# Vector engine schedule of the per-batch message-run and node-result stage in the GNN kernel: finer step waits, with result writing interleaved

A Trainium2 kernel in raw Bass, reviewed for correctness before it was run.

## The reference

~~~python
import numpy as np
import jax
import jax.numpy as jnp
def _softmax(x, axis=-1):
    return jax.nn.softmax(x, axis=axis)
def _gelu(x):
    return jax.nn.gelu(x, approximate=True)
def _silu(x):
    return jax.nn.silu(x)
def _sigmoid(x):
    return jax.nn.sigmoid(x)
def _layernorm(x, axis=-1, eps=1e-05):
    m = jnp.mean(x, axis=axis, keepdims=True)
    v = jnp.var(x, axis=axis, keepdims=True)
    return (x - m) / jnp.sqrt(v + eps)
def _scatter_add(tgt, idx, src, axis=0):
    return tgt.at[idx].add(src)
def _segment_sum(src, seg, n):
    return jax.ops.segment_sum(src, seg, n)
kernel_name = 'mk_gnn_resnorm_d1_gnn_r64_3a7596'
def setup_inputs(seed: int=0):
    np.random.seed(seed)
    _w = jnp.asarray
    def _rec_inputs():
        import jax
        import jax.numpy as jnp
        _gk = jax.random.key(seed)
        x = -0.0005121 + 1.001 * jax.random.normal(jax.random.fold_in(_gk, 1), (100000, 32), jnp.float32)
        _s = jax.random.randint(jax.random.fold_in(_gk, 2), (12500,), 0, 100000, jnp.int32)
        _d = jax.random.randint(jax.random.fold_in(_gk, 3), (12500,), 0, 100000, jnp.int32)
        _loop = jnp.arange(100000, dtype=jnp.int32)
        src = jnp.concatenate([_s, _d, _loop])
        dst = jnp.concatenate([_d, _s, _loop])
        _o = jnp.argsort(dst, stable=True)
        src = src[_o]
        dst = dst[_o]
        edge_attr_4 = 0.000398945 + 1.00003 * jax.random.normal(jax.random.fold_in(_gk, 11), (1700000, 4), jnp.float32)
        return (x, src, dst, edge_attr_4)
    x, src, dst, edge_attr_4 = _rec_inputs()
    def _L0_gnn_setup():
        import jax, jax.numpy as jnp
        import numpy as np
        N_NODES = 100000
        N_EDGES = 25000
        IN_DIM = 32
        HID = 64
        OUT_DIM = 32
        EDGE_DIM = 4
        key = jax.random.key(seed)
        ks = jax.random.split(key, 12)
        x = jax.random.normal(ks[0], (N_NODES, IN_DIM), dtype=jnp.float32)
        edge_index = jax.random.randint(ks[1], (2, N_EDGES), 0, N_NODES, dtype=jnp.int32)
        edge_attr = jax.random.normal(ks[2], (N_EDGES, EDGE_DIM), dtype=jnp.float32)
        def lin(k, fan_in, fan_out):
            kw, kb = jax.random.split(k)
            bound = 1.0 / np.sqrt(fan_in)
            W = jax.random.uniform(kw, (fan_in, fan_out), minval=-bound, maxval=bound, dtype=jnp.float32)
            b = jax.random.uniform(kb, (fan_out,), minval=-bound, maxval=bound, dtype=jnp.float32)
            return (W, b)
        W1, b1 = lin(ks[3], 2 * IN_DIM, HID)
        W2, b2 = lin(ks[4], HID, 2 * HID)
        W3, b3 = lin(ks[5], 2 * HID, HID)
        W4, b4 = lin(ks[6], HID, OUT_DIM)
        return {'x': x, 'edge_index': edge_index, 'edge_attr': edge_attr, 'W1': W1, 'b1': b1, 'W2': W2, 'b2': b2, 'W3': W3, 'b3': b3, 'W4': W4, 'b4': b4}
    _L0_gnn_all = _L0_gnn_setup()
    _L0_gnn_in = {k: v for k, v in _L0_gnn_all.items() if k in ('W1', 'b1', 'W2', 'b2', 'W3', 'b3', 'W4', 'b4')}
    del _L0_gnn_all
    return {'x': x, 'src': src, 'dst': dst, 'edge_attr_4': edge_attr_4, 'L0_gnn_W1': _L0_gnn_in['W1'], 'L0_gnn_b1': _L0_gnn_in['b1'], 'L0_gnn_W2': _L0_gnn_in['W2'], 'L0_gnn_b2': _L0_gnn_in['b2'], 'L0_gnn_W3': _L0_gnn_in['W3'], 'L0_gnn_b3': _L0_gnn_in['b3'], 'L0_gnn_W4': _L0_gnn_in['W4'], 'L0_gnn_b4': _L0_gnn_in['b4']}
def reference(x, src, dst, edge_attr_4, L0_gnn_W1, L0_gnn_b1, L0_gnn_W2, L0_gnn_b2, L0_gnn_W3, L0_gnn_b3, L0_gnn_W4, L0_gnn_b4):
    import jax
    import jax.numpy as jnp
    def _L0_gnn_ref(x, edge_index, edge_attr, W1, b1, W2, b2, W3, b3, W4, b4):
        import jax, jax.numpy as jnp
        import numpy as np
        N_NODES = 100000
        N_EDGES = 25000
        IN_DIM = 32
        HID = 64
        OUT_DIM = 32
        EDGE_DIM = 4
        j_idx = edge_index[0]
        i_idx = edge_index[1]
        x_j = x[j_idx]
        x_i = x[i_idx]
        msg = jnp.concatenate([x_i, x_j - x_i], axis=-1)
        h = jax.nn.relu(msg @ W1 + b1)
        h = jax.nn.relu(h @ W2 + b2)
        h = jax.nn.relu(h @ W3 + b3)
        m = h @ W4 + b4
        s = jax.ops.segment_sum(m, i_idx, num_segments=N_NODES)
        cnt = jax.ops.segment_sum(jnp.ones((m.shape[0],), m.dtype), i_idx, num_segments=N_NODES)
        return s / jnp.maximum(cnt, 1.0)[:, None]
    edge_index = jnp.stack([src, dst])
    x = _layernorm(x + _L0_gnn_ref(x, edge_index, edge_attr_4, L0_gnn_W1, L0_gnn_b1, L0_gnn_W2, L0_gnn_b2, L0_gnn_W3, L0_gnn_b3, L0_gnn_W4, L0_gnn_b4), axis=-1)
    return x
_drawn_inputs = setup_inputs
def setup_inputs(seed=0):
    import zlib
    import numpy as np
    out = dict(_drawn_inputs(seed))
    spreads = {}
    factors = {'L0_gnn_W1': 3.404, 'L0_gnn_b1': 8.0, 'L0_gnn_W2': 2.729, 'L0_gnn_b2': 4.996}
    for name, (base, spread) in spreads.items():
        noise = np.random.default_rng([zlib.crc32(name.encode()), seed]).standard_normal(out[name].shape)
        drawn = base * np.exp(spread * noise) if base else spread * noise
        out[name] = jnp.asarray(drawn.astype(out[name].dtype))
    for name, factor in factors.items():
        out[name] = (out[name] * factor).astype(out[name].dtype)
    return out
~~~

## The kernel before

This version passed the check below.

Parts that the change does not touch are left out, as marked.

~~~python
import concourse.bass as bass
from concourse import mybir
from contextlib import ExitStack
F32 = mybir.dt.float32
I32 = mybir.dt.int32
ALU = mybir.AluOpType
ACT = mybir.ActivationFunctionType
AX = mybir.AxisListType
P = 128
EPS = 1e-5
NOWHERE = 1 << 20
SRC_BITS = 17
TOP = 8
def wait(eng, sem, value):
    if isinstance(value, int) and value <= 0:
        return
    eng.wait_ge(sem, value)
class Count:
    def __init__(self, eng, sem):
        self.eng, self.sem, self.n = eng, sem, 0
        self.built = 0
    def up(self, instruction):
        instruction.then_inc(self.sem, 1)
        self.n = self.n + 1
        self.built += 1
    def settle(self):
        wait(self.eng, self.sem, self.n)
def gnn_program(nc, x, src, dst, W1, b1, W2, b2, W3, b3, W4, b4, out):
    N, D = x.shape
    E = src.shape[0]
    H1, H2, H3 = W1.shape[1], W2.shape[1], W3.shape[1]
    ROW = D + 1
    assert (2 * D, H1, H2, H3, W4.shape[1]) == (64, 64, 128, 64, 32) and N < 1 << SRC_BITS
    EDGE_COLS = -(-E // P)
    LAST_COLS = E - (P - 1) * EDGE_COLS
    SLOTS = 240
    BATCHES = SLOTS // TOP
    MERGE_STEPS = 2 + 5
    SEARCH_STEPS, RUNS_STEPS, FINISH_STEPS, BLOCK_STEPS = 10, 17, 2, 5
    LAST_STEPS = 9
    TILE_MARKS = 4
    KEY_TOP = 2048 + EDGE_COLS
    NPP = 16
    BLOCK = P * NPP
    FULL = N // BLOCK
    REST = (N - FULL * BLOCK) // NPP
    BLOCKS = FULL + 1
    assert 0 < REST < P and (N - FULL * BLOCK) % NPP == 0
    RING = 7
    BLOCK_TURNS = BLOCKS // RING
    LANDINGS = 4
    EARLY = 1
    PLAIN_TURNS = BLOCK_TURNS - EARLY
    PAIR_TURNS = (BATCHES - EARLY - 3) // 2
    SECTIONS = [("AB" * RING, PLAIN_TURNS), ("AB" * RING + "XS", EARLY), ("XSXSXS", 1), ("XSXS", PAIR_TURNS)]
    UNITS = "".join(pattern * turns for pattern, turns in SECTIONS)
    assert BLOCKS % RING == 0 and UNITS.count("A") == BLOCKS and UNITS.count("X") == BATCHES
    COUNTED = range(len(UNITS))
    TILE_OF = [sum(k in "AX" for k in UNITS[:u + 1]) - 1 for u in COUNTED]
    BLOCK_OF = [UNITS[:u + 1].count("A") - 1 for u in COUNTED]
    BATCH_OF = [UNITS[:u + 1].count("X") - 1 for u in COUNTED]
    ROUND_OF = [b // RING for b in BLOCK_OF]
    BUFFER_OF_BATCH = [0] * EARLY + [(b - EARLY + 1) % 2 for b in range(EARLY, BATCHES)]
    TILE_OF_BATCH = [TILE_OF[u] for u in COUNTED if UNITS[u] == "X"]
    X_AT = [u for u in COUNTED if UNITS[u] == "X"]
    TILE_BUFFER = [BLOCK_OF[u] % RING % 2 if UNITS[u] in "AB" else
                   1 if BATCH_OF[u] < EARLY else (BATCH_OF[u] - EARLY) % 2 for u in COUNTED]
    USERS_BEFORE = [[v for v in range(u) if TILE_BUFFER[v] == TILE_BUFFER[u] and TILE_OF[v] < TILE_OF[u]] for u in COUNTED]
    COPIED_AT = [TILE_OF[before[-1]] + 1 if before else 0 for before in USERS_BEFORE]
    FREE_AT = [before[-1] + 1 if before else 0 for before in USERS_BEFORE]
    NORM_AT = [BLOCK_OF[u] if UNITS[u] == "A" else u - X_AT[EARLY] + BLOCKS
               if 0 <= u - X_AT[EARLY] < 6 else -1 for u in COUNTED]
    SHORT = len(UNITS) - 4
    SQUARE_LAG, ROOT_LAG = 4, 6
    SUM_LAG, RESULT_LAG = 2, 4
    class Step:
# ... lines 77 to 85 left out
        def place(self, numbers, ring, shift=0):
            return numbers[self.ref + shift] % ring
    def run_steps(eng, step):
        start = 0
        for pattern, turns in SECTIONS:
# ... lines 91 to 105 left out
    table = nc.dram_tensor("sums_of_messages", (N, ROW), F32).ap()
# ... lines 107 to 112 left out
    with ExitStack() as ctx:
        def sb(name, shape, dt=F32):
            return ctx.enter_context(nc.sbuf_tensor(name, shape, dt))
        def sem(name):
            return ctx.enter_context(nc.semaphore(name))
# ... lines 118 to 230 left out
        def bank(name):
            return ctx.enter_context(nc.psum_tensor(name, [P, 512], F32))
# ... lines 233 to 293 left out
        WEIGHT_LOADS = 19
        EDGE_LOADS = 9
        SPLIT = (P - 1) // 16 * 16
        DVE_SETS = 10
        EVERY = list(COUNTED)
        def take_way(eng):
            eng.wait_ge(flag_ready, 2)
            return eng.value_load(flag[0:1, 0:1], min_val=0, max_val=1)
        def take_long(eng):
            return eng.value_load(long_flag[0:1, 0:1], min_val=0, max_val=1)
        block = ctx.enter_context(nc.Block())
        @block.sync
        def _(sp):
# ... lines 307 to 314 left out
            def load_block(b, ring):
                wait(sp, y_begun, b - RING + 1)
                if isinstance(b, int) and b == FULL:
                    sp.dma_start(x_in[0:REST, ring, :], x_rest).then_inc(x_loaded[ring], 16)
                else:
                    sp.dma_start(x_in[:, ring, :], x_blocks[b]).then_inc(x_loaded[ring], 16)
            def store_block(b, ring):
                rows = y[:, ring, :, :].rearrange("p c f -> p (c f)")
                wait(sp, result_ready, b + 1)
                if isinstance(b, int) and b == FULL:
                    sp.dma_start(out_rest, rows[0:REST]).then_inc(result_stored[ring], 16)
# ... lines 326 to 342 left out
            with sp.If(way == 0):
                sp.wait_ge(dve_set, DVE_SETS)
                sp.dma_start(table_blocks.rearrange("b p n -> p b n"),
                             zero_rows.unsqueeze(1).to_broadcast([P, FULL, NPP * ROW])).then_inc(table_started, 16)
                sp.dma_start(table_rest, zero_rows[0:REST]).then_inc(table_started, 16)
                sp.wait_ge(table_done, 1)
                def last_block(b):
                    wait(sp, end_stored, b * 16)
                    rest = isinstance(b, int) and b == FULL
                    rows = REST if rest else P
                    sp.dma_start(end_sums[0:rows].rearrange("p c f -> p (c f)"),
                                 table_rest if rest else table_blocks[b]).then_inc(end_loaded, 16)
                    sp.dma_start(end_x[0:rows].rearrange("p c f -> p (c f)"),
                                 x_rest if rest else x_blocks[b]).then_inc(end_loaded, 16)
                    sp.wait_ge(end_ready, b + 1)
                    sp.dma_start(out_rest if rest else out_blocks[b],
# ... lines 359 to 365 left out
        def _(act):
# ... lines 367 to 391 left out
            with act.If(way == 1):
                act.wait_ge(weights_in, 16 * WEIGHT_LOADS)
                act.wait_ge(dve_set, DVE_SETS)
                def act_step(st):
# ... lines 396 to 402 left out
                    if st.has(1) and st.kind(1) in "AX":
                        par = TILE_BUFFER[st.ref + 1]
                        act.wait_ge(transposed, st.of(TILE_OF, 1) + 1)
                        wait(act, h1_done, st.of(FREE_AT, 1))
                        act.activation(xT[:, par, :], t_ps[par][:, :], ACT.Copy).then_inc(xT_ready, 1)
                    if st.has():
                        act.wait_ge(h1_done, u + 1)
                        wait(act, h2_done, (u - 1) * 2)
                        act.activation(h1[:, st.ref % 2, :], h1_ps[:, :], ACT.Relu, bias=b1_sb[:, 0:1]).then_inc(h1_ready, 1)
                    if st.has(-1):
                        for j in range(2):
                            act.wait_ge(h2_done, (u - 1) * 2 + j + 1)
                            wait(act, h3_done, (u - 2) * 2)
                            act.activation(h2[:, (st.ref - 1) % 2, j, :], h2_ps[j][:, :], ACT.Relu,
                                           bias=b2_sb[:, 0:1]).then_inc(h2_ready, 1)
                    if st.has(-2):
                        act.wait_ge(h3_done, (u - 1) * 2)
                        wait(act, msg_done, u - 3)
                        act.activation(h3[:, st.ref % 2, :], h3_ps[:, :], ACT.Relu, bias=b3_sb[:, 0:1]).then_inc(h3_ready, 1)
                    if st.has(-3) and st.kind(-3) in "AB":
# ... lines 423 to 427 left out
                def norm(st):
                    n, ref = st.of(NORM_AT), NORM_AT[st.ref]
                    if 0 <= ref - SQUARE_LAG < BLOCKS:
                        b, r = n - SQUARE_LAG, (ref - SQUARE_LAG) % RING
                        act.wait_ge(y_ready, b + 1)
                        wait(act, square_summed, b if r == 0 else b - 1)
                        act.activation(square[:, r % 2, :, :], y[:, r, :, :], ACT.Square).then_inc(square_ready, 1)
                    if 0 <= ref - ROOT_LAG < BLOCKS:
# ... lines 436 to 439 left out
                def slot_root(batch):
                    act.wait_ge(slot_sums_ready, batch + 1)
                    act.activation(slot_std[:, bass.ds(batch * TOP, TOP)], slot_square_sum[:, bass.ds(batch * TOP, TOP)],
                                   ACT.Sqrt, bias=eps[:, 0:1], scale=1.0 / D).then_inc(slot_std_ready, 1)
                act.wait_ge(transposed, 1)
                act.activation(xT[:, 0, :], t_ps[0][:, :], ACT.Copy).then_inc(xT_ready, 1)
# ... lines 446 to 471 left out
        def _(pe):
# ... lines 473 to 482 left out
            with pe.If(way == 1):
                pe.wait_ge(weights_in, 16 * WEIGHT_LOADS)
                def transposes(st, shift):
                    par = TILE_BUFFER[st.ref + shift]
                    wait(pe, xT_ready, st.of(COPIED_AT, shift))
                    if st.kind(shift) == "X":
                        pe.wait_ge(pair_ready, st.of(BATCH_OF, shift) + 1)
# ... lines 490 to 498 left out
                def pe_step(st):
# ... lines 500 to 502 left out
                    if st.has():
                        par = TILE_BUFFER[st.ref]
                        pe.wait_ge(xT_ready, st.of(TILE_OF) + 1)
                        wait(pe, h1_ready, u)
                        lo, hi, w = {"A": (0, 64, w1_self), "B": (64, P, w1_self), "X": (0, P, w1_pair),
                                     "S": (0, P, w1_slot)}[st.kind()]
                        pe.matmul(h1_ps[:, :], w[lo:hi, :], xT[lo:hi, par, :], start=True, stop=True).then_inc(h1_done, 1)
                    if st.has(-1):
                        pe.wait_ge(h1_ready, u)
                        for j in range(2):
                            wait(pe, h2_ready, (u - 2) * 2 + j + 1)
                            pe.matmul(h2_ps[j][:, :], w2_twice[64 * j:64 * j + 64, :],
                                      h1[64 * j:64 * j + 64, (st.ref - 1) % 2, :], start=True, stop=True).then_inc(h2_done, 1)
                    if st.has(-2):
                        wait(pe, h3_ready, u - 2)
                        for j in range(2):
                            pe.wait_ge(h2_ready, (u - 2) * 2 + j + 1)
                            pe.matmul(h3_ps[64 * j:64 * j + 64, :], w3_sb[:, :], h2[:, st.ref % 2, j, :],
                                      start=True, stop=True).then_inc(h3_done, 1)
                    if st.has(-3):
                        k = st.kind(-3)
                        pe.wait_ge(h3_ready, u - 2)
                        if k == "X":
                            wait(pe, extras_taken, st.of(BATCH_OF, -3))
                        elif k in "AB":
                            wait(pe, self_stored, st.of(BLOCK_OF, -3) * 2 + "AB".index(k))
                        place = self_ps if k in "AB" else extra_ps[:, "XS".index(k) * 256:]
                        for j in range(4):
# ... lines 531 to 539 left out
                pe.matmul(self_ps[:, 0:ROW], equal[:, :], part_sum[:, 0, :], start=True, stop=False)
                pe.matmul(self_ps[:, 0:ROW], equal_last[:, :], part_sum[:, 1, :], start=False, stop=True).then_inc(merged, 1)
            with pe.If(way == 0):
                pe.wait_ge(weights_in, 16 * WEIGHT_LOADS)
# ... lines 544 to 565 left out
        def _(pool):
# ... lines 567 to 595 left out
            def merge_gather(number):
                hold(merge_asked, number)
                pool.indirect_dma_start(table_rows[:, :], None, table[:, :],
                                        bass.IndirectOffsetOnAxis(merge_index[:, 0:1], 0)).then_inc(merge_gathered, 16)
            def merge_scatter(number):
                hold(merge_rows_ready, number)
# ... lines 602 to 606 left out
            with pool.If(way == 1):
# ... lines 608 to 621 left out
                def scatter(turn, i):
                    hold(rows_ready, (turn * 2 + i) * 2 + 2)
                    for s in range(TOP):
                        pool.indirect_dma_start(
                            out[:, :], bass.IndirectOffsetOnAxis(out_now[:, i, s:s + 1], 0), rows_now[:, i, s, :], None,
                            bounds_check=N - 1, oob_is_err=False).then_inc(rows_stored[i], 16)
                for i in range(LANDINGS):
                    gather(0, i)
# ... lines 630 to 669 left out
            with pool.If(way == 0):
                marks.n = marks_before
                hold(table_started, 32)
                def pool_tile(t):
                    hold(merge_asked, t + 1)
                    pool.indirect_dma_start(tile_x[:, 0:D], None, x[:, :],
                                            bass.IndirectOffsetOnAxis(merge_index[:, 0:1], 0)).then_inc(tile_gathered, 16)
                    pool.indirect_dma_start(tile_x[:, D:2 * D], None, x[:, :],
                                            bass.IndirectOffsetOnAxis(merge_src[:, 0:1], 0)).then_inc(tile_gathered, 16)
                    hold(merge_stored, t * 16)
                    merge_gather(t + 1)
# ... lines 681 to 691 left out
        def _(dve):
            steps = Count(dve, dve_steps)
            def merge_start(column, number):
                dve.tensor_scalar(merge_index[:, :], column, float(N - 1), None, ALU.min).then_inc(merge_asked, 1)
                dve.tensor_scalar(dst_diag[:, :], ident[:, :], column, None, ALU.mult).then_inc(diag_ready, 1)
            def merge_equal(column, number):
                dve.wait_ge(dst_spread, number)
# ... lines 699 to 709 left out
            def merge_finish(totals, number):
                dve.wait_ge(merged, number)
                dve.wait_ge(merge_gathered, number * 16)
                steps.settle()
                dve.tensor_tensor(new_rows[:, :], table_rows[:, :], totals, ALU.add).then_inc(merge_rows_ready, 1)
            dve.memset(dst_sb[96:P, LAST_COLS:EDGE_COLS], NOWHERE).then_inc(pads_set, 1)
            dve.memset(nxt_sb[96:P, LAST_COLS - 1:EDGE_COLS], NOWHERE).then_inc(pads_set, 1)
            dve.memset(src_sb[96:P, LAST_COLS:EDGE_COLS], 0).then_inc(pads_set, 1)
            dve.memset(msg[:, :, :], 1.0).then_inc(dve_set, 1)
            dve.memset(same_run[:, :, :], 0.0).then_inc(dve_set, 1)
            dve.memset(run_sum[:, :, :], 0.0).then_inc(dve_set, 1)
            dve.memset(part_sum[:, :, :], 0.0).then_inc(dve_set, 1)
            dve.memset(tile_msg[:, :], 1.0).then_inc(dve_set, 1)
            dve.memset(eps[:, :], EPS).then_inc(dve_set, 1)
# ... lines 724 to 772 left out
            def search(batch):
# ... lines 774 to 790 left out
                dve.tensor_scalar(dst_of_slot[:, bass.ds(batch * TOP + 1, TOP)], slot_dst[:, :],
                                  float(NOWHERE), None, ALU.add).then_inc(slots_found, 1)
            def keep(batch, i):
                dve.wait_ge(batch_gathered[i], (batch - i) * (16 * 2 * TOP // LANDINGS) + 16 * 2 * TOP)
                here = kept[:, bass.ds(batch, 1), :, :].rearrange("p b s f -> p (b s) f")
                dve.tensor_copy(here[:, :, 0:D], gathered[:, i, :, 0:D]).then_inc(batch_kept, 1)
                dve.tensor_tensor(here[:, :, D:2 * D], gathered[:, i, :, D:2 * D], gathered[:, i, :, 0:D],
                                  ALU.subtract).then_inc(batch_kept, 1)
            def stage(batch, ref):
                buf = BUFFER_OF_BATCH[ref]
                last = max([b for b in range(ref) if BUFFER_OF_BATCH[b] == buf], default=None)
                if last is not None:
                    wait(dve, transposed, moved(batch, ref, TILE_OF_BATCH, TILE_OF_BATCH[last] + 1))
                dve.wait_ge(batch_kept, batch * 2 + 2)
                dve.tensor_copy(x_pair[:, buf, :, :].rearrange("p s f -> p (s f)"),
                                kept[:, bass.ds(batch, 1), :, :].rearrange("p b s f -> p (b s f)")).then_inc(pair_ready, 1)
            def moved(batch, ref, numbers, value):
                if isinstance(batch, int):
                    return value
                per_batch = numbers[ref] - numbers[ref - 1]
                return batch * per_batch + (value - ref * per_batch)
            def look_at_runs():
                here, left, right = dst_of_slot[:, 1:SLOTS + 1], dst_of_slot[:, 0:SLOTS], dst_of_slot[:, 2:SLOTS + 2]
                first = dst_of_slot[:, 1:2]
                dve.wait_ge(slots_found, BATCHES)
                steps.up(dve.tensor_tensor(same_run[:, :, 1:TOP + 1], here.rearrange("p (b s) -> p b s", s=TOP),
                                           left.rearrange("p (b s) -> p b s", s=TOP), ALU.is_equal))
                steps.up(dve.tensor_scalar(part_mask[:, 0, :], here, first, None, ALU.is_equal))
                steps.up(dve.tensor_scalar(not_first[:, :], here, first, None, ALU.not_equal))
                steps.up(dve.tensor_scalar(part_mask[:, 1, :], here, last_dst[:, 0:1], None, ALU.is_equal))
                steps.up(dve.tensor_tensor(run_end[:, :], here, right, ALU.not_equal))
                steps.settle()
                steps.up(dve.tensor_tensor(part_mask[:, 1, :], part_mask[:, 1, :], not_first[:, :], ALU.mult))
                steps.up(dve.tensor_tensor(run_end[:, :], run_end[:, :], not_first[:, :], ALU.mult))
                steps.settle()
                steps.up(dve.scalar_tensor_tensor(out=run_end[:, :], in0=here, scalar=float(NOWHERE), in1=run_end[:, :],
                                                  op0=ALU.subtract, op1=ALU.mult))
                steps.settle()
                steps.up(dve.tensor_scalar(out_index[:, :], run_end[:, :], float(NOWHERE), None, ALU.add))
                steps.settle()
            def runs(batch, ref):
                steps.settle()
                steps.up(dve.tensor_copy(msg[:, :, 0:1], run_sum[:, :, TOP:TOP + 1]))
                steps.up(dve.tensor_copy(go_on[:, :, :], same_run[:, bass.ds(batch, 1), :].to_broadcast([P, ROW, TOP + 1])))
                dve.wait_ge(msg_done, moved(batch, ref, X_AT, X_AT[ref] + 2))
                steps.up(dve.tensor_tensor(msg[:, 0:D, 1:TOP + 1], extra_ps[:, 0:TOP * D].rearrange("p (s f) -> p f s", f=D),
                                           base_row[:, 0:D].unsqueeze(2).to_broadcast([P, D, TOP]), ALU.add))
                dve.tensor_tensor(slot_msg[:, :, :], extra_ps[:, TOP * D:2 * TOP * D].rearrange("p (s f) -> p s f", f=D),
                                  base_row[:, 0:D].unsqueeze(1).to_broadcast([P, TOP, D]), ALU.add).then_inc(extras_taken, 1)
                steps.settle()
                dve.wait_ge(extras_taken, batch + 1)
                if isinstance(batch, int) and batch == 0:
                    steps.up(dve.tensor_copy(first_self[:, :], slot_msg[:, 0, :]))
                    steps.up(dve.tensor_copy(first_x[:, :], kept[:, 0, 0, 0:D]))
                steps.up(dve.tensor_tensor_scan(run_sum[:, :, :].rearrange("p f s -> p (f s)"),
                                                go_on[:, :, :].rearrange("p f s -> p (f s)"),
                                                msg[:, :, :].rearrange("p f s -> p (f s)"), 0.0, ALU.mult, ALU.add))
                steps.up(dve.tensor_tensor(part[:, :, :, :], msg[:, :, 1:TOP + 1].unsqueeze(1).to_broadcast([P, 2, ROW, TOP]),
                                           part_mask[:, :, bass.ds(batch * TOP, TOP)].unsqueeze(2).to_broadcast(
                                               [P, 2, ROW, TOP]), ALU.mult))
                steps.settle()
                steps.up(dve.tensor_tensor(slot_msg[:, :, :], slot_msg[:, :, :],
                                           run_sum[:, 0:D, 1:TOP + 1].rearrange("p f s -> p s f"), ALU.add))
                steps.up(dve.tensor_scalar(slot_count[:, :], run_sum[:, D, 1:TOP + 1], 1.0, None, ALU.add))
                steps.settle()
                steps.up(dve.tensor_reduce(part_add[:, :, :], part[:, :, :, :], AX.X, ALU.add))
                steps.up(dve.reciprocal(slot_share[:, :], slot_count[:, :]))
                steps.settle()
                steps.up(dve.tensor_tensor(part_sum[:, :, :], part_sum[:, :, :], part_add[:, :, :], ALU.add))
                steps.up(dve.tensor_tensor(slot_msg[:, :, :], slot_msg[:, :, :],
                                           slot_share[:, :].unsqueeze(2).to_broadcast([P, TOP, D]), ALU.mult))
                steps.settle()
                steps.up(dve.tensor_tensor(slot_x[:, :, :], slot_msg[:, :, :],
                                           x_i_of(batch), ALU.add))
                steps.settle()
                steps.up(dve.tensor_reduce(slot_sum[:, :], slot_x[:, :, :], AX.X, ALU.add))
                steps.settle()
                steps.up(dve.tensor_scalar(slot_mean[:, :], slot_sum[:, :], 1.0 / D, None, ALU.mult))
                steps.settle()
                rows = x_i_of(batch)
                steps.up(dve.tensor_tensor(rows, slot_x[:, :, :],
                                           slot_mean[:, :].unsqueeze(2).to_broadcast([P, TOP, D]), ALU.subtract))
                steps.settle()
                steps.up(dve.tensor_tensor(slot_square[:, :, :], rows, rows, ALU.mult))
                steps.settle()
                dve.tensor_reduce(slot_square_sum[:, bass.ds(batch * TOP, TOP)], slot_square[:, :, :], AX.X,
                                  ALU.add).then_inc(slot_sums_ready, 1)
                dve.wait_ge(slot_sums_ready, batch + 1)
                steps.up(dve.memset(mark[:, :], 0.0))
            def x_i_of(batch):
                return kept[:, bass.ds(batch, 1), :, 0:D].rearrange("p b s f -> p (b s) f")
            def finish(batch, i, times):
                dve.wait_ge(slot_std_ready, batch + 1)
                steps.settle()
                steps.up(dve.reciprocal(slot_rstd[:, :], slot_std[:, bass.ds(batch * TOP, TOP)]))
                steps.settle()
                wait(dve, rows_stored[i], times)
                dve.tensor_copy(out_now[:, i, :], out_index[:, bass.ds(batch * TOP, TOP)]).then_inc(rows_ready, 1)
                dve.tensor_tensor(rows_now[:, i, :, :], x_i_of(batch),
                                  slot_rstd[:, :].unsqueeze(2).to_broadcast([P, TOP, D]), ALU.mult).then_inc(rows_ready, 1)
                dve.wait_ge(rows_ready, batch * 2 + 2)
                steps.up(dve.memset(mark[:, :], 0.0))
            def block(b, ref, round_):
                inside = not isinstance(b, int)
                steps.settle()
                if ref < BLOCKS:
                    r = ref % RING
                    dve.wait_ge(self_stored, b * 2 + 2)
                    wait(dve, result_stored[r], round_ * 16)
                    dve.tensor_tensor(y[:, r, :, :], x_in[:, r, :].rearrange("p (c f) -> p c f", f=D),
                                      base_row[:, 0:D].unsqueeze(1).to_broadcast([P, NPP, D]), ALU.add).then_inc(y_begun, 1)
                    dve.wait_ge(y_begun, b + 1)
                    steps.up(dve.tensor_tensor(y[:, r, :, :], y[:, r, :, :],
                                               self_msg[:, r, :].rearrange("p (c f) -> p c f", f=D), ALU.add))
                    steps.settle()
                    steps.up(dve.tensor_reduce(y_sum[:, :], y[:, r, :, :], AX.X, ALU.add))
                    steps.settle()
                    steps.up(dve.tensor_scalar(y_mean[:, :], y_sum[:, :], 1.0 / D, None, ALU.mult))
                    steps.settle()
                    dve.tensor_tensor(y[:, r, :, :], y[:, r, :, :], y_mean[:, :].unsqueeze(2).to_broadcast([P, NPP, D]),
                                      ALU.subtract).then_inc(y_ready, 1)
                if 0 <= ref - SUM_LAG < BLOCKS:
                    c, r = b - SUM_LAG, (ref - SUM_LAG) % RING
                    dve.wait_ge(square_ready, c + 1)
                    dve.tensor_reduce(square_sum[:, r, :], square[:, r % 2, :, :], AX.X, ALU.add).then_inc(square_summed, 1)
                if 0 <= ref - RESULT_LAG < BLOCKS:
                    c, r = b - RESULT_LAG, (ref - RESULT_LAG) % RING
                    dve.wait_ge(std_ready, c + 1)
                    wait(dve, result_ready, c)
                    steps.up(dve.reciprocal(rstd[:, :], std[:, r, :]))
                    steps.settle()
                    dve.tensor_tensor(y[:, r, :, :], y[:, r, :, :], rstd[:, :].unsqueeze(2).to_broadcast([P, NPP, D]),
                                      ALU.mult).then_inc(result_ready, 1)
                if ref < BLOCKS:
                    dve.wait_ge(y_ready, b + 1)
                    steps.up(dve.memset(mark[:, :], 0.0))
            def end_layernorm(c, number):
                ys = end_y[:, 0:c, :]
                steps.settle()
                steps.up(dve.tensor_reduce(end_mean[:, 0:c], ys, AX.X, ALU.add))
                steps.settle()
                steps.up(dve.tensor_scalar(end_count[:, 0:c], end_mean[:, 0:c], 1.0 / D, None, ALU.mult))
# ... lines 933 to 936 left out
                steps.settle()
                dve.tensor_reduce(end_mean[:, 0:c], end_square[:, 0:c, :], AX.X, ALU.add).then_inc(end_summed, 1)
                dve.wait_ge(end_std_ready, number + 1)
                steps.up(dve.reciprocal(end_count[:, 0:c], end_std[:, 0:c]))
# ... lines 941 to 943 left out
            with dve.If(way == 1):
                FIRST_SEARCHES, PER_TURN = 6, 4
                TURN_STEPS = RING * BLOCK_STEPS + PER_TURN * SEARCH_STEPS
                for batch in range(FIRST_SEARCHES):
                    search(batch)
                def turn_of_blocks(turn):
                    inside = not isinstance(turn, int)
                    for r in range(RING):
                        block(turn * RING + r, (RING if inside else turn * RING) + r, turn)
                        if r % 2 == 0 and (inside or turn > 0 or r >= 4):
                            keep(turn * LANDINGS + (r // 2 - 2), (r // 2 - 2) % LANDINGS)
                        if r < PER_TURN and (inside or turn < PLAIN_TURNS):
                            search(turn * PER_TURN + FIRST_SEARCHES + r)
                        if not inside and turn >= PLAIN_TURNS:
                            if r == 1:
                                stage(turn - PLAIN_TURNS, turn - PLAIN_TURNS)
                            if r == 3 and turn > PLAIN_TURNS:
                                runs(turn - PLAIN_TURNS - 1, turn - PLAIN_TURNS - 1)
                            if r in (3, 5) and turn == BLOCK_TURNS - 1:
                                stage(EARLY + (r - 3) // 2, EARLY + (r - 3) // 2)
                turn_of_blocks(0)
                start, built = steps.n, steps.built
# ... lines 966 to 969 left out
                steps.n = start + (PLAIN_TURNS - 1) * TURN_STEPS
                assert FIRST_SEARCHES + PLAIN_TURNS * PER_TURN == BATCHES
                look_at_runs()
                for turn in range(PLAIN_TURNS, BLOCK_TURNS):
                    turn_of_blocks(turn)
                stage(EARLY + 2, EARLY + 2)
                block(BLOCKS, BLOCKS, 0)
                runs(EARLY - 1, EARLY - 1)
                block(BLOCKS + 1, BLOCKS + 1, 0)
                stage(EARLY + 3, EARLY + 3)
                block(BLOCKS + 2, BLOCKS + 2, 0)
                runs(EARLY, EARLY)
                block(BLOCKS + 3, BLOCKS + 3, 0)
                for batch in (BATCHES - 4, BATCHES - 3):
                    keep(batch, batch % LANDINGS)
                with dve.If(long_rows == 1):
                    for batch in (BATCHES - 2, BATCHES - 1):
                        keep(batch, batch % LANDINGS)
                with dve.If(long_rows == 0):
                    dve.wait_ge(batch_kept, 2 * (BATCHES - 2))
                    for batch in (BATCHES - 2, BATCHES - 1):
                        for k in range(2):
                            dve.tensor_copy(kept[:, batch, :, k * D:(k + 1) * D],
                                            kept[:, batch - 2, :, k * D:(k + 1) * D]).then_inc(batch_kept, 1)
                def next_runs(batch, ref):
                    if not isinstance(batch, int) or batch + 3 < BATCHES:
                        stage(batch + 3, ref + 3)
                    runs(batch, ref)
                def one_pair(pair):
                    for i in range(2):
                        next_runs(pair * 2 + i, (pair if isinstance(pair, int) else 2) * 2 + i)
                        finish(pair * 2 + (i - 2), i, (pair - 1) * (16 * TOP))
                assert EARLY == 1
                one_pair(1)
                start, built = steps.n, steps.built
                with dve.Fori(2, BATCHES // 2 - 2) as pair:
                    steps.n = (pair - 2) * (2 * (RUNS_STEPS + FINISH_STEPS)) + start
                    one_pair(pair)
                assert steps.built == built + 2 * (RUNS_STEPS + FINISH_STEPS)
                steps.n = start + (BATCHES // 2 - 4) * 2 * (RUNS_STEPS + FINISH_STEPS)
                one_pair(BATCHES // 2 - 2)
                before_last = steps.n
                with dve.If(long_rows == 1):
                    one_pair(BATCHES // 2 - 1)
                    for i in range(2):
                        finish(BATCHES - 2 + i, i, (BATCHES // 2 - 1) * (16 * TOP))
                    steps.settle()
                steps.n = before_last
                with dve.If(long_rows == 0):
                    for i in range(2):
                        finish(BATCHES - 4 + i, i, (BATCHES // 2 - 2) * (16 * TOP))
                    steps.settle()
                steps = Count(dve, dve_end_steps)
                steps.settle()
                merge_start(dst_of_slot[:, 1:2], 1)
                dve.wait_ge(dst_spread, 1)
                steps.up(dve.tensor_scalar(equal_last[:, :], t_ps[1][:, 0:P], last_dst[:, 0:1], None, ALU.is_equal))
                steps.settle()
                merge_equal(dst_of_slot[:, 1:2], 1)
                dve.wait_ge(merged, 1)
                steps.settle()
                steps.up(dve.tensor_scalar(end_count[:, 0:1], self_ps[:, D:ROW], 1.0, None, ALU.add))
                steps.up(dve.tensor_tensor(end_y[:, 0, :], self_ps[:, 0:D], first_self[:, :], ALU.add))
                steps.settle()
                steps.up(dve.reciprocal(end_mean[:, 0:1], end_count[:, 0:1]))
                steps.settle()
                steps.up(dve.tensor_scalar(end_y[:, 0, :], end_y[:, 0, :], end_mean[:, 0:1], None, ALU.mult))
                steps.settle()
                steps.up(dve.tensor_tensor(end_y[:, 0, :], end_y[:, 0, :], first_x[:, :], ALU.add))
                end_layernorm(1, 0)
                dve.tensor_scalar(end_row[:, :], end_y[:, 0, :], end_count[:, 0:1], None, ALU.mult).then_inc(end_ready, 1)
            with dve.If(way == 0):
                steps = Count(dve, dve_end_steps)
                def dve_tile(t):
                    steps.settle()
                    wait(dve, merge_stored, t * 16)
                    steps.up(dve.tensor_copy(merge_dst[:, :], dst_sb[:, bass.ds(t, 1)]))
                    steps.up(dve.tensor_copy(merge_src[:, :], src_sb[:, bass.ds(t, 1)]))
                    steps.settle()
                    merge_start(merge_dst[:, 0:1], t + 1)
# ... lines 1050 to 1052 left out
                    dve.wait_ge(tile_pe, t * 7 + 7)
                    dve.tensor_tensor(tile_msg[:, 0:D], extra_ps[:, 0:D], base_row[:, 0:D], ALU.add).then_inc(tile_msg_ready, 1)
                    merge_finish(self_ps[:, 0:ROW], t + 1)
                dve_tile(0)
# ... lines 1057 to 1062 left out
                def last_block(b):
# ... lines 1064 to 1074 left out
                    dve.tensor_tensor(end_y, end_y, end_count[:, :].unsqueeze(2).to_broadcast([P, NPP, D]),
                                      ALU.mult).then_inc(end_ready, 1)
                    dve.wait_ge(end_ready, b + 1)
                last_block(0)
# ... lines 1079 to 1083 left out
_INS = ["x", "src", "dst", "L0_gnn_W1", "L0_gnn_b1", "L0_gnn_W2", "L0_gnn_b2", "L0_gnn_W3", "L0_gnn_b3",
        "L0_gnn_W4", "L0_gnn_b4"]
def kernel(**inputs):
# ... lines 1087 to 1091 left out
    for name in _INS:
        a = np.ascontiguousarray(inputs[name])
        arrays[f"in_{name}"] = a
        args.append(nc.dram_tensor(f"in_{name}", a.shape, mybir.dt.from_np(a.dtype), kind="ExternalInput").ap())
    out = nc.dram_tensor("out_0", arrays["in_x"].shape, F32, kind="ExternalOutput").ap()
# ... lines 1097 to 1100 left out
~~~

## The change

The change shortens the chain of full waits on the Vector engine in `runs`, which sums messages over runs of equal destinations and starts their layernorm. Most instructions now wait only for the step whose result they need, and independent instructions are placed between a producer and its consumer. `finish` becomes a list of three small pieces that `runs` issues in the gaps of its layernorm chain, for the batch two before. The two trailing waits with their `mark` memsets go away, and waits placed at the next reuse of the buffers replace them.

~~~diff
--- before.py
+++ after.py
@@ -22,10 +22,10 @@
     def up(self, instruction):
         instruction.then_inc(self.sem, 1)
         self.n = self.n + 1
         self.built += 1
-    def settle(self):
-        wait(self.eng, self.sem, self.n)
+    def settle(self, n=None):
+        wait(self.eng, self.sem, self.n if n is None else n)
 def gnn_program(nc, x, src, dst, W1, b1, W2, b2, W3, b3, W4, b4, out):
     N, D = x.shape
     E = src.shape[0]
     H1, H2, H3 = W1.shape[1], W2.shape[1], W3.shape[1]
@@ -35,9 +35,9 @@
     LAST_COLS = E - (P - 1) * EDGE_COLS
     SLOTS = 240
     BATCHES = SLOTS // TOP
     MERGE_STEPS = 2 + 5
-    SEARCH_STEPS, RUNS_STEPS, FINISH_STEPS, BLOCK_STEPS = 10, 17, 2, 5
+    SEARCH_STEPS, RUNS_STEPS, FINISH_STEPS, BLOCK_STEPS = 10, 16, 1, 5
     LAST_STEPS = 9
     TILE_MARKS = 4
     KEY_TOP = 2048 + EDGE_COLS
     NPP = 16
@@ -827,70 +827,95 @@
                                                   op0=ALU.subtract, op1=ALU.mult))
                 steps.settle()
                 steps.up(dve.tensor_scalar(out_index[:, :], run_end[:, :], float(NOWHERE), None, ALU.add))
                 steps.settle()
-            def runs(batch, ref):
+            def runs(batch, ref, between=()):
+                between = iter(between)
+                def other():
+                    for instruction in between:
+                        instruction()
+                        return
                 steps.settle()
                 steps.up(dve.tensor_copy(msg[:, :, 0:1], run_sum[:, :, TOP:TOP + 1]))
                 steps.up(dve.tensor_copy(go_on[:, :, :], same_run[:, bass.ds(batch, 1), :].to_broadcast([P, ROW, TOP + 1])))
                 dve.wait_ge(msg_done, moved(batch, ref, X_AT, X_AT[ref] + 2))
                 steps.up(dve.tensor_tensor(msg[:, 0:D, 1:TOP + 1], extra_ps[:, 0:TOP * D].rearrange("p (s f) -> p f s", f=D),
                                            base_row[:, 0:D].unsqueeze(2).to_broadcast([P, D, TOP]), ALU.add))
+                messages = steps.n
                 dve.tensor_tensor(slot_msg[:, :, :], extra_ps[:, TOP * D:2 * TOP * D].rearrange("p (s f) -> p s f", f=D),
                                   base_row[:, 0:D].unsqueeze(1).to_broadcast([P, TOP, D]), ALU.add).then_inc(extras_taken, 1)
-                steps.settle()
-                dve.wait_ge(extras_taken, batch + 1)
                 if isinstance(batch, int) and batch == 0:
+                    dve.wait_ge(extras_taken, 1)
                     steps.up(dve.tensor_copy(first_self[:, :], slot_msg[:, 0, :]))
                     steps.up(dve.tensor_copy(first_x[:, :], kept[:, 0, 0, 0:D]))
+                steps.settle(messages)
                 steps.up(dve.tensor_tensor_scan(run_sum[:, :, :].rearrange("p f s -> p (f s)"),
                                                 go_on[:, :, :].rearrange("p f s -> p (f s)"),
                                                 msg[:, :, :].rearrange("p f s -> p (f s)"), 0.0, ALU.mult, ALU.add))
+                sums = steps.n
                 steps.up(dve.tensor_tensor(part[:, :, :, :], msg[:, :, 1:TOP + 1].unsqueeze(1).to_broadcast([P, 2, ROW, TOP]),
                                            part_mask[:, :, bass.ds(batch * TOP, TOP)].unsqueeze(2).to_broadcast(
                                                [P, 2, ROW, TOP]), ALU.mult))
-                steps.settle()
+                parts = steps.n
+                steps.settle(sums)
+                steps.up(dve.tensor_scalar(slot_count[:, :], run_sum[:, D, 1:TOP + 1], 1.0, None, ALU.add))
+                counts = steps.n
+                dve.wait_ge(extras_taken, batch + 1)
                 steps.up(dve.tensor_tensor(slot_msg[:, :, :], slot_msg[:, :, :],
                                            run_sum[:, 0:D, 1:TOP + 1].rearrange("p f s -> p s f"), ALU.add))
-                steps.up(dve.tensor_scalar(slot_count[:, :], run_sum[:, D, 1:TOP + 1], 1.0, None, ALU.add))
-                steps.settle()
+                steps.settle(counts)
+                steps.up(dve.reciprocal(slot_share[:, :], slot_count[:, :]))
+                shares = steps.n
+                steps.settle(parts)
                 steps.up(dve.tensor_reduce(part_add[:, :, :], part[:, :, :, :], AX.X, ALU.add))
-                steps.up(dve.reciprocal(slot_share[:, :], slot_count[:, :]))
-                steps.settle()
-                steps.up(dve.tensor_tensor(part_sum[:, :, :], part_sum[:, :, :], part_add[:, :, :], ALU.add))
+                additions = steps.n
+                steps.settle(shares)
                 steps.up(dve.tensor_tensor(slot_msg[:, :, :], slot_msg[:, :, :],
                                            slot_share[:, :].unsqueeze(2).to_broadcast([P, TOP, D]), ALU.mult))
-                steps.settle()
-                steps.up(dve.tensor_tensor(slot_x[:, :, :], slot_msg[:, :, :],
-                                           x_i_of(batch), ALU.add))
-                steps.settle()
+                means = steps.n
+                steps.settle(additions)
+                steps.up(dve.tensor_tensor(part_sum[:, :, :], part_sum[:, :, :], part_add[:, :, :], ALU.add))
+                steps.settle(means)
+                steps.up(dve.tensor_tensor(slot_x[:, :, :], slot_msg[:, :, :], x_i_of(batch), ALU.add))
+                slot_ys = steps.n
+                other()
+                steps.settle(slot_ys)
                 steps.up(dve.tensor_reduce(slot_sum[:, :], slot_x[:, :, :], AX.X, ALU.add))
-                steps.settle()
+                slot_sums = steps.n
+                other()
+                steps.settle(slot_sums)
                 steps.up(dve.tensor_scalar(slot_mean[:, :], slot_sum[:, :], 1.0 / D, None, ALU.mult))
-                steps.settle()
+                slot_means = steps.n
+                other()
+                steps.settle(slot_means)
                 rows = x_i_of(batch)
                 steps.up(dve.tensor_tensor(rows, slot_x[:, :, :],
                                            slot_mean[:, :].unsqueeze(2).to_broadcast([P, TOP, D]), ALU.subtract))
-                steps.settle()
+                centred = steps.n
+                other()
+                steps.settle(centred)
+                wait(dve, slot_sums_ready, batch)
                 steps.up(dve.tensor_tensor(slot_square[:, :, :], rows, rows, ALU.mult))
                 steps.settle()
                 dve.tensor_reduce(slot_square_sum[:, bass.ds(batch * TOP, TOP)], slot_square[:, :, :], AX.X,
                                   ALU.add).then_inc(slot_sums_ready, 1)
-                dve.wait_ge(slot_sums_ready, batch + 1)
-                steps.up(dve.memset(mark[:, :], 0.0))
             def x_i_of(batch):
                 return kept[:, bass.ds(batch, 1), :, 0:D].rearrange("p b s f -> p (b s) f")
             def finish(batch, i, times):
-                dve.wait_ge(slot_std_ready, batch + 1)
-                steps.settle()
-                steps.up(dve.reciprocal(slot_rstd[:, :], slot_std[:, bass.ds(batch * TOP, TOP)]))
-                steps.settle()
-                wait(dve, rows_stored[i], times)
-                dve.tensor_copy(out_now[:, i, :], out_index[:, bass.ds(batch * TOP, TOP)]).then_inc(rows_ready, 1)
-                dve.tensor_tensor(rows_now[:, i, :, :], x_i_of(batch),
-                                  slot_rstd[:, :].unsqueeze(2).to_broadcast([P, TOP, D]), ALU.mult).then_inc(rows_ready, 1)
-                dve.wait_ge(rows_ready, batch * 2 + 2)
-                steps.up(dve.memset(mark[:, :], 0.0))
+                at = []
+                def deviations():
+                    dve.wait_ge(slot_std_ready, batch + 1)
+                    wait(dve, rows_ready, batch * 2)
+                    steps.up(dve.reciprocal(slot_rstd[:, :], slot_std[:, bass.ds(batch * TOP, TOP)]))
+                    at.append(steps.n)
+                def nodes():
+                    wait(dve, rows_stored[i], times)
+                    dve.tensor_copy(out_now[:, i, :], out_index[:, bass.ds(batch * TOP, TOP)]).then_inc(rows_ready, 1)
+                def results():
+                    steps.settle(at[0])
+                    dve.tensor_tensor(rows_now[:, i, :, :], x_i_of(batch),
+                                      slot_rstd[:, :].unsqueeze(2).to_broadcast([P, TOP, D]), ALU.mult).then_inc(rows_ready, 1)
+                return [deviations, nodes, results]
             def block(b, ref, round_):
                 inside = not isinstance(b, int)
                 steps.settle()
                 if ref < BLOCKS:
@@ -990,16 +1015,14 @@
                     for batch in (BATCHES - 2, BATCHES - 1):
                         for k in range(2):
                             dve.tensor_copy(kept[:, batch, :, k * D:(k + 1) * D],
                                             kept[:, batch - 2, :, k * D:(k + 1) * D]).then_inc(batch_kept, 1)
-                def next_runs(batch, ref):
-                    if not isinstance(batch, int) or batch + 3 < BATCHES:
-                        stage(batch + 3, ref + 3)
-                    runs(batch, ref)
                 def one_pair(pair):
                     for i in range(2):
-                        next_runs(pair * 2 + i, (pair if isinstance(pair, int) else 2) * 2 + i)
-                        finish(pair * 2 + (i - 2), i, (pair - 1) * (16 * TOP))
+                        batch, ref = pair * 2 + i, (pair if isinstance(pair, int) else 2) * 2 + i
+                        if not isinstance(pair, int) or batch + 3 < BATCHES:
+                            stage(batch + 3, ref + 3)
+                        runs(batch, ref, finish(pair * 2 + (i - 2), i, (pair - 1) * (16 * TOP)))
                 assert EARLY == 1
                 one_pair(1)
                 start, built = steps.n, steps.built
                 with dve.Fori(2, BATCHES // 2 - 2) as pair:
@@ -1011,14 +1034,16 @@
                 before_last = steps.n
                 with dve.If(long_rows == 1):
                     one_pair(BATCHES // 2 - 1)
                     for i in range(2):
-                        finish(BATCHES - 2 + i, i, (BATCHES // 2 - 1) * (16 * TOP))
+                        for instruction in finish(BATCHES - 2 + i, i, (BATCHES // 2 - 1) * (16 * TOP)):
+                            instruction()
                     steps.settle()
                 steps.n = before_last
                 with dve.If(long_rows == 0):
                     for i in range(2):
-                        finish(BATCHES - 4 + i, i, (BATCHES // 2 - 2) * (16 * TOP))
+                        for instruction in finish(BATCHES - 4 + i, i, (BATCHES // 2 - 2) * (16 * TOP)):
+                            instruction()
                     steps.settle()
                 steps = Count(dve, dve_end_steps)
                 steps.settle()
                 merge_start(dst_of_slot[:, 1:2], 1)
~~~

## The check

The check is the build for the chip, then a run in the instruction-level simulator with its race detector on. The run must end, and the outputs must be finite and agree with the reference within bounds. The ways it can end:

A. it passes
B. a data race: two accesses to the same memory (SBUF, PSUM or DRAM) that nothing orders, a PSUM bank conflict among them
C. a semaphore race: a wait that different increments can meet, or an increment or clear that is not ordered with a wait and can change what the wait sees
D. deadlock or hang: instructions wait on each other for ever, whether the build finds the cycle, the simulator stops, or the run times out
E. NaN or inf turns up in an output or on the way
F. wrong values: finite, but they differ from the reference by more than the check allows
G. a read of memory that was never written or still holds another tile's data, or an access out of bounds
H. the build refuses the kernel: no space, an operand or instruction that the hardware rules do not allow, or a check of the builder such as low-precision accumulation
I. the chip stops the program with an error

## The review, before the run

**Partial waits on `dve_steps`.** This is the main risk. `steps.settle(sums)` can run while the `part` multiply, one increment later, is still in flight. All increments of this semaphore come from the Vector engine, which is a strict FIFO, so the value `sums` means that the scan and everything before it finished. The earlier version already relies on this. ACT adds two to `h2_ready` per unit and PE waits for the odd value. `extras_taken` also releases the earlier `msg` read of `extra_ps`, although only the later instruction increments it.

**Walk through `runs`.** The 16 steps are `msg` column 0, `go_on`, `msg`, scan, `part`, `slot_count`, `slot_msg` add, `slot_share`, `part_add`, `slot_msg` multiply, `part_sum`, `slot_x`, `slot_sum`, `slot_mean`, `rows`, `slot_square`.
- The scan reads `go_on` and `msg`, both covered by `settle(messages)`. The previous readers of `run_sum` are covered too.
- The `slot_msg` add needs the unnumbered PSUM add, covered by `dve.wait_ge(extras_taken, batch + 1)`, and the scan, covered by `sums`.
- `shares` is `counts + 2`, so `settle(shares)` also covers the `slot_msg` add at `counts + 1`.
- `part_add` waits for `parts` and `part_sum` for `additions`. `slot_x` waits for `means`, and the layernorm chain waits link by link.
- For batch 0, `first_self` waits for `extras_taken` 1. Its read precedes the scan, so `settle(sums)` closes it before `slot_msg` is overwritten. `first_x` is read well before `rows` replaces `kept`.

**`slot_square` reuse.** The end of `runs` no longer waits for its reduce. `wait(dve, slot_sums_ready, batch)` stands before the next write and counts exactly the reduces of batches 0 to batch−1. ACT still waits for `batch + 1` before it reads `slot_square_sum`.

**`finish` pieces.** `other()` is called four times for three pieces, so all of them are issued in order.
- `slot_rstd` was last read by the previous `results`. `wait(dve, rows_ready, batch * 2)` covers it, since each batch adds two.
- `out_now` and `rows_now` are both written after `wait(dve, rows_stored[i], times)`, with `times` unchanged. POOL still holds for both increments.
- `results` waits for `at[0]`, the number of its own reciprocal. `kept` of batch−2 was centred two runs earlier.
- The closures take `batch`, `i` and `times` as parameters, so the loop over `i` cannot rebind them.

**Deadlock.** `deviations` of batch−2 now waits inside `runs(batch)`, before that batch raises `slot_sums_ready`. `slot_root(batch-2)` needs only `batch-1` on that semaphore, which earlier runs supplied. `stage(batch+3)` and the `extras_taken` increment have already been issued, so PE and ACT have what they had at the old place. `rows_stored[i]` depends only on scatters fed by earlier batches.

**Counts.** `RUNS_STEPS` 16 and `FINISH_STEPS` 1 give 34 per pair, matching the `built` assertion. The loop runs pairs 2 to 12, 11 trips, matching `BATCHES // 2 - 4`. Batch 0's two extra steps lie before `start`. `TURN_STEPS` contains neither constant.

**Tail.** Long rows finish 28 and 29 with `rows_stored` 14·128; short rows finish 26 and 27 with 13·128. The final `steps.settle()` no longer proves that the last `rows_now` write ended. POOL takes that from `rows_ready`, and the closing merge code touches neither `rows_now` nor `slot_rstd`.

**Numerics and shapes.** The operands and the arithmetic order of each value are unchanged. No new tile, dtype or access pattern appears.

**Least trusted place.** The removed end-of-`runs` and end-of-`finish` waits deserve the least trust. If hidden allocation lines made `slot_square` or `rows_now` share bytes with another scratch tile, the narrower waits would expose it. Nothing shown suggests such a view.

Chances: A 0.87, B 0.05, C 0.02, D 0.02, E 0.005, F 0.015, G 0.005, H 0.01, I 0.005.
Forecast: A

## The result

The version passed the check.

## Which parts matter

Each of these was run through the same check:

- the change without its part at lines 873 to 879 (from `steps.settle()`) of the kernel before: was refused by the build ("AssertionError:  /   line 1121, in kernel: gnn_program(nc, *args, out) /   line 691, in gnn_program: @block.vector")
- the change without its part at lines 883 to 1001 (from `dve.wait_ge(slot_std_ready, batch + 1)`) of the kernel before: was refused by the build ("AssertionError:  /   line 1120, in kernel: gnn_program(nc, *args, out) /   line 691, in gnn_program: @block.vector")

## Why

**One counter, one engine, one order.** Every shown `dve_steps` increment comes from a Vector instruction through `steps.up`, and the Vector queue is a strict FIFO. A value saved right after an instruction therefore names that instruction and all earlier ones. `self.n = self.n + 1` binds a new value, so a saved `sums` or `centred` does not move later. The kernel before already relied on the same property: PE waits for the odd values of `h2_ready`, which ACT raises twice per unit. That kernel passed, and so did this one, with partial waits in most of `runs`.

**`slot_msg` and `slot_share`.** Suppose `slot_count` brings the counter to c. The `slot_msg` add is then c+1 and the reciprocal c+2. `steps.settle(shares)` waits for c+2, so the multiply has both inputs. The add has its own inputs from `steps.settle(sums)` and `dve.wait_ge(extras_taken, batch + 1)`. Had the multiply waited for `counts`, it could have read `slot_share` and `slot_msg` with both writers in flight, which is a race (not run).

**The layernorm chain with other work between.** `slot_ys`, `slot_sums`, `slot_means` and `centred` are each saved after their producer and before `other()`. The consumer thus waits for its own input, not for the inserted piece. Saving a number before `steps.up` would ask for one increment too few (not run).

**All pieces of `finish` are issued.** `runs` calls `other()` four times and `finish` returns three pieces. With only two calls, `results` would be lost. `rows_ready` would then stay short of the value that POOL holds for in `hold(rows_ready, (turn * 2 + i) * 2 + 2)`, which is a hang (not run). The step assertion would not see this, because `nodes` and `results` do not count in `dve_steps`.

**No wait on the future.** Inside `runs(batch)`, `deviations` needs `slot_std_ready` at batch−1. `slot_root(batch-2)` needs `slot_sums_ready` at batch−1, which earlier calls of `runs` raise. `wait(dve, slot_sums_ready, batch)` stands ahead of this batch's own reduce. Writing `batch + 1` there would make the engine wait for an instruction behind it (not run).

**Loop numbers.** `runs` now has 16 steps and `finish` 1, so a pair has 34. `steps.n = (pair - 2) * (2 * (RUNS_STEPS + FINISH_STEPS)) + start` uses the same 34.

The two runs with a part left out fit this count. Keeping the old tail of `runs` leaves its `mark` memset, so `runs` has 17 steps and a pair 36 by the shown code. Keeping the old `finish` leaves its memset, so `finish` has 2 steps and a pair again has 36. Both builds stopped with an `AssertionError` in the Vector block. The message does not print which assertion, but `assert steps.built == built + 2 * (RUNS_STEPS + FINISH_STEPS)` is the shown one whose count changes.

**What is not settled.** Both runs stopped at build, so they say nothing about races. No run removes a single new wait. By the in-order argument, `settle(centred)` may already cover the previous reduce of `slot_square`, and inside `runs` the wait of `deviations` on `rows_ready` may be spare in the same way. In the two tail loops it is not: no `settle` stands between the `results` of the first `finish` and the `deviations` of the second, which overwrites `slot_rstd`. The ACT loop that calls `slot_root`, and parts of POOL, are left out; the pass covers them, the text does not.

## On a chip

The Trainium skill's "VectorE: DVE Perf Modes" says that the pipeline drain does not make a same-engine read after write safe and that a semaphore does; the shown code in `runs` and `finish` keeps a wait between each producer and its consumer. Nothing shown measures whether the interleaved pieces shorten the stage on a chip, or exercises its real timing.

## The review in hindsight

The forecast was right. Two steps decided it. The first was the reading of partial waits: "the value `sums` means that the scan and everything before it finished", backed by two places in the passing kernel that need the same property, `h2_ready` and `extras_taken`. The second was the numbered list of 16 steps, which allowed each `settle` to be compared with its producer and gave "34 per pair, matching the `built` assertion". Both runs with a part left out were refused in a way that fits that count.

One small inconsistency remains. The review named the removed end-of-stage waits as the place of least trust and credited the new `slot_sums_ready` and `rows_ready` waits with closing the reuse. By its own in-order argument, a later `settle` already covers the earlier reduce and, inside `runs`, the earlier `results`. For the second `finish` of each tail loop the `rows_ready` wait is the one that covers it, as the review said. Inside `runs` those places were therefore less exposed than it suggested.

The sharper risk, which it checked only briefly, was the number of `other()` calls against the number of pieces, because the step assertion cannot catch a lost `results`.

## What to carry to other kernels

When a full wait is split into waits on saved counter values, confirm first that all increments of that counter come from one engine that finishes its instructions in order. Then number the increments and check, for each instruction, that the saved value is at least that of every producer it reads and of every earlier reader or writer of what it overwrites; those that do not raise this counter need a later value of it or a wait of their own. When steps are added to or removed from a loop body, recompute the per-trip constant: here an assertion, by the count the one on steps built per trip, refused two mixed versions before any run. Such an assertion covers only what that counter counts, so increments on other semaphores need their own tally against the waits.
